# Write-back of the mixture-of-experts tile results to DRAM by indirect DMA in the expert phase

A Trainium2 kernel in raw Bass, reviewed for correctness before it was run.

## The reference

~~~python
import numpy as np
import jax
import jax.numpy as jnp
def _softmax(x, axis=-1):
    return jax.nn.softmax(x, axis=axis)
def _gelu(x):
    return jax.nn.gelu(x, approximate=True)
def _silu(x):
    return jax.nn.silu(x)
def _sigmoid(x):
    return jax.nn.sigmoid(x)
def _layernorm(x, axis=-1, eps=1e-05):
    m = jnp.mean(x, axis=axis, keepdims=True)
    v = jnp.var(x, axis=axis, keepdims=True)
    return (x - m) / jnp.sqrt(v + eps)
def _scatter_add(tgt, idx, src, axis=0):
    return tgt.at[idx].add(src)
def _segment_sum(src, seg, n):
    return jax.ops.segment_sum(src, seg, n)
kernel_name = 'mk_seq_postln_d2_jaxref_r8_7e7147'
def setup_inputs(seed: int=0):
    np.random.seed(seed)
    _w = jnp.asarray
    def _L0_attn_setup():
        import jax, jax.numpy as jnp
        import numpy as np
        N_HEADS = 16
        key = jax.random.key(seed)
        k1, k2, k3 = jax.random.split(key, 3)
        B, T, C = (4, 256, 128)
        x = jax.random.normal(k1, (B, T, C), dtype=jnp.float32)
        w_qkv = jax.random.normal(k2, (C, 3 * C), dtype=jnp.float32) * (1.0 / np.sqrt(C))
        w_out = jax.random.normal(k3, (C, C), dtype=jnp.float32) * (1.0 / np.sqrt(C))
        return {'x': x, 'w_qkv': w_qkv, 'w_out': w_out}
    _L0_attn_in = _L0_attn_setup()
    def _L0_ffn_setup():
        import jax, jax.numpy as jnp
        import numpy as np
        D_IN, D_HID = (128, 512)
        def _ternary(key, shape):
            return jax.random.randint(key, shape, -1, 2).astype(jnp.float32)
        def _tlin(x, w, s):
            return jnp.einsum('bsi,oi->bso', x, w) * s
        key = jax.random.key(seed)
        ks = jax.random.split(key, 12)
        inv = lambda fan: 1.0 / np.sqrt(fan).astype(np.float32)
        return {'x': jax.random.normal(ks[0], (4, 256, D_IN), dtype=jnp.float32), 'w1_w': _ternary(ks[1], (D_HID, D_IN)), 'w1_s': jax.random.uniform(ks[2], (D_HID,), dtype=jnp.float32) * inv(D_IN), 'w2_w': _ternary(ks[3], (D_HID, D_IN)), 'w2_s': jax.random.uniform(ks[4], (D_HID,), dtype=jnp.float32) * inv(D_IN), 'h1_w': _ternary(ks[5], (D_HID, D_HID)), 'h1_s': jax.random.uniform(ks[6], (D_HID,), dtype=jnp.float32) * inv(D_HID), 'h2_w': _ternary(ks[7], (D_HID, D_HID)), 'h2_s': jax.random.uniform(ks[8], (D_HID,), dtype=jnp.float32) * inv(D_HID), 'w3_w': _ternary(ks[9], (D_IN, D_HID)), 'w3_s': jax.random.uniform(ks[10], (D_IN,), dtype=jnp.float32) * inv(D_HID)}
    _L0_ffn_in = _L0_ffn_setup()
    def _L1_attn_setup():
        import jax, jax.numpy as jnp
        import numpy as np
        B, S, DIM = (2, 1024, 128)
        NH, NKV, HD = (16, 4, 64)
        GROUPS = NH // NKV
        CHUNK = 128
        THETA = 10000.0
        def _slopes(h):
            return jnp.asarray([2.0 ** (-8.0 / h * (i + 1)) for i in range(h)], dtype=jnp.float32)
        def _rope_tables(s, d):
            inv = 1.0 / THETA ** (np.arange(0, d, 2, dtype=np.float64) / d)
            freqs = np.outer(np.arange(s, dtype=np.float64), inv)
            emb = np.concatenate([freqs, freqs], axis=-1)
            return (jnp.asarray(np.cos(emb), jnp.float32), jnp.asarray(np.sin(emb), jnp.float32))
        def _apply_rope(x, cos, sin):
            x1, x2 = jnp.split(x, 2, axis=-1)
            rot = jnp.concatenate([-x2, x1], axis=-1)
            return x * cos + rot * sin
        def _lightning_attn(q, k, v, slopes, chunk):
            b, h, s, d = q.shape
            nc = s // chunk
            t = jnp.arange(chunk, dtype=jnp.float32)
            sl = slopes[:, None, None]
            mask = jnp.where(t[:, None] >= t[None, :], jnp.exp(-sl * (t[:, None] - t[None, :])), 0.0)
            q_dec = jnp.exp(-slopes[:, None] * (t + 1.0))[..., None]
            k_dec = jnp.exp(-slopes[:, None] * (chunk - 1.0 - t))[..., None]
            blk_dec = jnp.exp(-slopes * chunk)[None, :, None, None]
            def to_chunks(x):
                return x.reshape(b, h, nc, chunk, d).transpose(2, 0, 1, 3, 4)
            qc, kc, vc = (to_chunks(q), to_chunks(k), to_chunks(v))
            def step(kv, inp):
                qi, ki, vi = inp
                scores = jnp.einsum('bhtd,bhsd->bhts', qi, ki) * mask
                o = jnp.einsum('bhts,bhsd->bhtd', scores, vi) + jnp.einsum('bhtd,bhde->bhte', qi * q_dec, kv)
                kv = blk_dec * kv + jnp.einsum('bhtd,bhte->bhde', ki * k_dec, vi)
                return (kv, o)
            kv0 = jnp.zeros((b, h, d, d), q.dtype)
            _, outs = jax.lax.scan(step, kv0, (qc, kc, vc))
            return outs.transpose(1, 2, 0, 3, 4).reshape(b, h, s, d)
        key = jax.random.key(seed)
        k0, k1, k2, k3, k4 = jax.random.split(key, 5)
        x = jax.random.normal(k0, (B, S, DIM), jnp.float32)
        Wq = jax.random.normal(k1, (NH * HD, DIM), jnp.float32) * 0.02
        Wk = jax.random.normal(k2, (NKV * HD, DIM), jnp.float32) * 0.02
        Wv = jax.random.normal(k3, (NKV * HD, DIM), jnp.float32) * 0.02
        Wo = jax.random.normal(k4, (DIM, NH * HD), jnp.float32) * 0.02
        return {'x': x, 'Wq': Wq, 'Wk': Wk, 'Wv': Wv, 'Wo': Wo}
    _L1_attn_in = _L1_attn_setup()
    def _L1_ffn_setup():
        import jax, jax.numpy as jnp
        import numpy as np
        B, P, D, D_MLP, E, K = (2, 256, 128, 512, 8, 2)
        key = jax.random.key(seed)
        k_x, k_g, k_in, k_out = jax.random.split(key, 4)
        s_in = 1.0 / np.sqrt(D).astype(np.float32)
        s_out = 1.0 / np.sqrt(D_MLP).astype(np.float32)
        return {'x': jax.random.normal(k_x, (B, P, D), dtype=jnp.float32), 'W_gate': jax.random.normal(k_g, (D, E), dtype=jnp.float32) * s_in, 'W_in': jax.random.normal(k_in, (E, D, D_MLP), dtype=jnp.float32) * s_in, 'b_in': jnp.zeros((E, D_MLP), dtype=jnp.float32), 'W_out': jax.random.normal(k_out, (E, D_MLP, D), dtype=jnp.float32) * s_out, 'b_out': jnp.zeros((E, D), dtype=jnp.float32)}
    _L1_ffn_in = _L1_ffn_setup()
    _d = {'L0_attn_x': _L0_attn_in['x'], 'L0_attn_w_qkv': _L0_attn_in['w_qkv'], 'L0_attn_w_out': _L0_attn_in['w_out'], 'L0_ffn_w1_w': _L0_ffn_in['w1_w'], 'L0_ffn_w1_s': _L0_ffn_in['w1_s'], 'L0_ffn_w2_w': _L0_ffn_in['w2_w'], 'L0_ffn_w2_s': _L0_ffn_in['w2_s'], 'L0_ffn_h1_w': _L0_ffn_in['h1_w'], 'L0_ffn_h1_s': _L0_ffn_in['h1_s'], 'L0_ffn_h2_w': _L0_ffn_in['h2_w'], 'L0_ffn_h2_s': _L0_ffn_in['h2_s'], 'L0_ffn_w3_w': _L0_ffn_in['w3_w'], 'L0_ffn_w3_s': _L0_ffn_in['w3_s'], 'L1_attn_Wq': _L1_attn_in['Wq'], 'L1_attn_Wk': _L1_attn_in['Wk'], 'L1_attn_Wv': _L1_attn_in['Wv'], 'L1_attn_Wo': _L1_attn_in['Wo'], 'L1_ffn_W_gate': _L1_ffn_in['W_gate'], 'L1_ffn_W_in': _L1_ffn_in['W_in'], 'L1_ffn_b_in': _L1_ffn_in['b_in'], 'L1_ffn_W_out': _L1_ffn_in['W_out'], 'L1_ffn_b_out': _L1_ffn_in['b_out']}
    _x0 = _d['L0_attn_x']
    _d['L0_attn_x'] = jax.random.normal(jax.random.fold_in(jax.random.key(seed), 1), (4, 1024, 128), dtype=_x0.dtype)
    del _x0
    return _d
def reference(L0_attn_x, L0_attn_w_qkv, L0_attn_w_out, L0_ffn_w1_w, L0_ffn_w1_s, L0_ffn_w2_w, L0_ffn_w2_s, L0_ffn_h1_w, L0_ffn_h1_s, L0_ffn_h2_w, L0_ffn_h2_s, L0_ffn_w3_w, L0_ffn_w3_s, L1_attn_Wq, L1_attn_Wk, L1_attn_Wv, L1_attn_Wo, L1_ffn_W_gate, L1_ffn_W_in, L1_ffn_b_in, L1_ffn_W_out, L1_ffn_b_out):
    def _L0_attn_ref(x, w_qkv, w_out):
        import jax, jax.numpy as jnp
        import numpy as np
        N_HEADS = 16
        B, T, C = x.shape
        H = N_HEADS
        D = C // H
        qkv = x @ w_qkv
        q, k, v = jnp.split(qkv, 3, axis=-1)
        q = q.reshape(B, T, H, D).transpose(0, 2, 1, 3)
        k = k.reshape(B, T, H, D).transpose(0, 2, 1, 3)
        v = v.reshape(B, T, H, D).transpose(0, 2, 1, 3)
        scale = 1.0 / np.sqrt(D)
        scores = jnp.einsum('bhqd,bhkd->bhqk', q, k) * scale
        causal = jnp.tril(jnp.ones((T, T), dtype=bool))
        scores = jnp.where(causal[None, None, :, :], scores, -jnp.inf)
        weights = jax.nn.softmax(scores, axis=-1)
        out = jnp.einsum('bhqk,bhkd->bhqd', weights, v)
        out = out.transpose(0, 2, 1, 3).reshape(B, T, C)
        return out @ w_out
    def _L0_ffn_ref(x, w1_w, w1_s, w2_w, w2_s, h1_w, h1_s, h2_w, h2_s, w3_w, w3_s):
        import jax, jax.numpy as jnp
        import numpy as np
        D_IN, D_HID = (128, 512)
        def _ternary(key, shape):
            return jax.random.randint(key, shape, -1, 2).astype(jnp.float32)
        def _tlin(x, w, s):
            return jnp.einsum('bsi,oi->bso', x, w) * s
        h = jax.nn.silu(_tlin(x, w1_w, w1_s)) * _tlin(x, w2_w, w2_s)
        h = jax.nn.gelu(_tlin(h, h1_w, h1_s), approximate=False)
        h = jax.nn.gelu(_tlin(h, h2_w, h2_s), approximate=False)
        return _tlin(h, w3_w, w3_s)
    def _L1_attn_ref(x, Wq, Wk, Wv, Wo):
        import jax, jax.numpy as jnp
        import numpy as np
        B, S, DIM = (2, 1024, 128)
        NH, NKV, HD = (16, 4, 64)
        GROUPS = NH // NKV
        CHUNK = 128
        THETA = 10000.0
        def _slopes(h):
            return jnp.asarray([2.0 ** (-8.0 / h * (i + 1)) for i in range(h)], dtype=jnp.float32)
        def _rope_tables(s, d):
            inv = 1.0 / THETA ** (np.arange(0, d, 2, dtype=np.float64) / d)
            freqs = np.outer(np.arange(s, dtype=np.float64), inv)
            emb = np.concatenate([freqs, freqs], axis=-1)
            return (jnp.asarray(np.cos(emb), jnp.float32), jnp.asarray(np.sin(emb), jnp.float32))
        def _apply_rope(x, cos, sin):
            x1, x2 = jnp.split(x, 2, axis=-1)
            rot = jnp.concatenate([-x2, x1], axis=-1)
            return x * cos + rot * sin
        def _lightning_attn(q, k, v, slopes, chunk):
            b, h, s, d = q.shape
            nc = s // chunk
            t = jnp.arange(chunk, dtype=jnp.float32)
            sl = slopes[:, None, None]
            mask = jnp.where(t[:, None] >= t[None, :], jnp.exp(-sl * (t[:, None] - t[None, :])), 0.0)
            q_dec = jnp.exp(-slopes[:, None] * (t + 1.0))[..., None]
            k_dec = jnp.exp(-slopes[:, None] * (chunk - 1.0 - t))[..., None]
            blk_dec = jnp.exp(-slopes * chunk)[None, :, None, None]
            def to_chunks(x):
                return x.reshape(b, h, nc, chunk, d).transpose(2, 0, 1, 3, 4)
            qc, kc, vc = (to_chunks(q), to_chunks(k), to_chunks(v))
            def step(kv, inp):
                qi, ki, vi = inp
                scores = jnp.einsum('bhtd,bhsd->bhts', qi, ki) * mask
                o = jnp.einsum('bhts,bhsd->bhtd', scores, vi) + jnp.einsum('bhtd,bhde->bhte', qi * q_dec, kv)
                kv = blk_dec * kv + jnp.einsum('bhtd,bhte->bhde', ki * k_dec, vi)
                return (kv, o)
            kv0 = jnp.zeros((b, h, d, d), q.dtype)
            _, outs = jax.lax.scan(step, kv0, (qc, kc, vc))
            return outs.transpose(1, 2, 0, 3, 4).reshape(b, h, s, d)
        b, s, _ = x.shape
        q = (x @ Wq.T).reshape(b, s, NH, HD).transpose(0, 2, 1, 3)
        k = (x @ Wk.T).reshape(b, s, NKV, HD).transpose(0, 2, 1, 3)
        v = (x @ Wv.T).reshape(b, s, NKV, HD).transpose(0, 2, 1, 3)
        cos, sin = _rope_tables(s, HD)
        q = _apply_rope(q, cos, sin)
        k = _apply_rope(k, cos, sin)
        k = jnp.repeat(k, GROUPS, axis=1)
        v = jnp.repeat(v, GROUPS, axis=1)
        out = _lightning_attn(q, k, v, _slopes(NH), CHUNK)
        out = out.transpose(0, 2, 1, 3).reshape(b, s, NH * HD)
        return out @ Wo.T
    def _L1_ffn_ref(x, W_gate, W_in, b_in, W_out, b_out):
        import jax, jax.numpy as jnp
        import numpy as np
        B, P, D, D_MLP, E, K = (2, 256, 128, 512, 8, 2)
        gate_logits = jnp.einsum('bpd,de->bpe', x, W_gate)
        top_w, top_idx = jax.lax.top_k(gate_logits, K)
        top_w = jax.nn.softmax(top_w, axis=-1)
        combine = jnp.einsum('bpke,bpk->bpe', jax.nn.one_hot(top_idx, E, dtype=x.dtype), top_w)
        out = jnp.zeros_like(x)
        for e in range(E):
            h = jax.nn.gelu(jnp.einsum('bpd,dm->bpm', x, W_in[e]) + b_in[e], approximate=False)
            y = jnp.einsum('bpm,md->bpd', h, W_out[e]) + b_out[e]
            out = out + combine[..., e, None] * y
        return out
    x = L0_attn_x
    x = _layernorm(x + _L0_attn_ref(x, L0_attn_w_qkv, L0_attn_w_out), axis=-1)
    x = _layernorm(x + _L0_ffn_ref(x, L0_ffn_w1_w, L0_ffn_w1_s, L0_ffn_w2_w, L0_ffn_w2_s, L0_ffn_h1_w, L0_ffn_h1_s, L0_ffn_h2_w, L0_ffn_h2_s, L0_ffn_w3_w, L0_ffn_w3_s), axis=-1)
    x = _layernorm(x + _L1_attn_ref(x, L1_attn_Wq, L1_attn_Wk, L1_attn_Wv, L1_attn_Wo), axis=-1)
    x = _layernorm(x + _L1_ffn_ref(x, L1_ffn_W_gate, L1_ffn_W_in, L1_ffn_b_in, L1_ffn_W_out, L1_ffn_b_out), axis=-1)
    return x
_drawn_inputs = setup_inputs
def setup_inputs(seed=0):
    import zlib
    import numpy as np
    out = dict(_drawn_inputs(seed))
    spreads = {'L1_ffn_b_in': (0.0, 0.1), 'L1_ffn_b_out': (0.0, 0.1)}
    factors = {'L0_ffn_w1_w': 3.378,
     'L0_ffn_w1_s': 5.553,
     'L0_ffn_w2_w': 3.269,
     'L0_ffn_w2_s': 5.12,
     'L0_ffn_h1_w': 3.311,
     'L0_ffn_h1_s': 6.304,
     'L0_ffn_h2_w': 3.126,
     'L0_ffn_h2_s': 4.635,
     'L0_ffn_w3_w': 3.45,
     'L0_ffn_w3_s': 5.805}
    for name, (base, spread) in spreads.items():
        noise = np.random.default_rng([zlib.crc32(name.encode()), seed]).standard_normal(out[name].shape)
        drawn = base * np.exp(spread * noise) if base else spread * noise
        out[name] = jnp.asarray(drawn.astype(out[name].dtype))
    for name, factor in factors.items():
        out[name] = (out[name] * factor).astype(out[name].dtype)
    return out
~~~

## The kernel before

This version passed the check below.

Parts that the change does not touch are left out, as marked.

~~~python
from contextlib import ExitStack
import numpy as np
import concourse.bass as bass
from concourse import mybir
F32 = mybir.dt.float32
BF16 = mybir.dt.bfloat16
U32 = mybir.dt.uint32
ALU = mybir.AluOpType
ACT = mybir.ActivationFunctionType
AX = mybir.AxisListType
P = 128
B, T, C = 4, 1024, 128
NT = B * T
EPS = 1e-5
H0, D0 = 16, 8
HQ = 4
NU = B * (H0 // HQ)
KT = T // P
QC = T // 512
PARTS = 3
SROWS = PARTS * PARTS * D0
MROW = 96
SCALE0 = float(D0) ** -0.5
NEG = -1.0e30
NBANK = 3
NSLOT = 12
# ... lines 27 to 44 left out
GROUPS = exp_plan()
NG = len(GROUPS)
STEPS = [s for _, g in GROUPS for s in g]
NS = len(STEPS)
DIAGONAL = [g for g, (_, st) in enumerate(GROUPS) if any(x[2] == x[1] * P for y in st for x in y)]
GROUP_OF = [g for g, (_, steps) in enumerate(GROUPS) for _ in steps]
HALF_GROUP = 1 + max(g for g, (_, st) in enumerate(GROUPS) if any(min(x[1] * P, x[2]) < 512 for y in st for x in y))
FIRST_STEP = [GROUP_OF.index(g) for g in range(NG)]
ITEMS = max_plan()
NI = len(ITEMS) + 1
KEYS_ITEM = min(k for k, (_, _, k0, _) in enumerate(ITEMS) if k0)
HALF_ITEM = min(k for k, (qt, _, _, _) in enumerate(ITEMS) if qt >= 4)
assert NS % NBANK == 0 and NS % NSLOT == 0 and NI % 2 == 0
CHAIN_SLOT = 7
EARLY = 3
PER_GROUP = [HALF_ITEM - EARLY, 3, 2, 2, 2, 2, 3]
# ... lines 61 to 69 left out
HALF = 64
NSTEP = 4
LATE = ["wo0", "w1", "w2", "h12", "w3", "s1", "s2", "sh1", "sh2", "s3", "wq", "wk", "wv", "wo1", "wo1s",
        "mask1", "qdec", "kdec", "bdec", "wgate", "b_in", "iota",
        "before", "token", "region", "upto", "multiples", "number"]
ARENA = 40128
NEAR = 36960
NE, TOPK = 8, 2
REGION = NT + P
NTILE = TOPK * NT // P + NE
ROW = C + 2
XG = 8
assert NTILE % XG == 0
def program(nc, a, out):
    with ExitStack() as ctx:
        def sb(name, shape, dt=F32):
            return ctx.enter_context(nc.sbuf_tensor(name, shape, dt))
        def sem(name):
            return ctx.enter_context(nc.semaphore(name))
        banks = ctx.enter_context(nc.psum_tensor("banks", [P, 8, 512], F32))
        q_parts = nc.dram_tensor("q_parts", [NU, HQ, PARTS * D0, T], BF16, kind="Internal").ap()
        k_parts = nc.dram_tensor("k_parts", [NU, HQ, PARTS * D0, T], BF16, kind="Internal").ap()
        rows = nc.dram_tensor("rows", [NE * REGION + NE * P, ROW], F32, kind="Internal").ap()
        best = nc.dram_tensor("best", [TOPK * NT + 2 * NE * P, C], F32, kind="Internal").ap()
        rest_d = nc.dram_tensor("rest_d", [T // P, P, B, C], F32, kind="Internal").ap()
        att_t = nc.dram_tensor("att_t", [NU, HQ, D0, T], F32, kind="Internal").ap()
        att_s = nc.dram_tensor("att_s", [NU, HQ, D0, T], F32, kind="Internal").ap()
# ... lines 97 to 145 left out
        CST = 3
# ... lines 147 to 185 left out
        NCH = 2 * B
        ONE = 16 * PARTS
        AMONG = {2 * n + 1: n for n in range(4, NCH)}
# ... lines 189 to 244 left out
        NITER = T // P + 2
# ... lines 246 to 248 left out
        reuse = carve(q_all.rearrange("p a b -> p (a b)"), 8 * 512)
        x_g, y_g = reuse([P, XG, ROW]), reuse([P, XG, C])
        x_gT, h_g = reuse([P, 4, P]), reuse([P, 2, 512])
        mv_e, st_e = reuse([P, T // P, B, 2]), reuse([P, T // P, B, 8])
# ... lines 253 to 258 left out
        STEPS_TAB = 16
# ... lines 260 to 274 left out
        s_down, s_y, s_bias = sem("s_down"), sem("s_y"), sem("s_bias")
        s_back = [sem(f"s_back{k}") for k in range(XG)]
        s_rest = sem("s_rest")
        s_parts = [sem(f"s_parts{k}") for k in range(T // P)]
# ... lines 279 to 287 left out
        class Tape:
            def __init__(self, eng, me, it, live, before):
# ... lines 290 to 295 left out
                self.users = [{} for _ in range(8)]
                self.part = None
            def wait(self, need):
                name, ago = (need, 0) if isinstance(need, str) else need
                if ago:
                    if self.before is None:
                        return
                    line, k = self.before.where[name]
# ... lines 304 to 317 left out
            def flush(self):
                if self.null:
# ... lines 320 to 324 left out
                    self.null = 0
            def do(self, who, name, needs, fn, line=None, apart=False):
                line = line or who
                unit = 1 if line == who else 16
                if self.me == who and self.eng is not None:
                    if self.part in self.live:
                        self.flush()
# ... lines 332 to 348 left out
            def bank(self):
                k = len(self.held)
                if k >= 8:
                    need = self.held[k - 8]
                elif self.before is None:
                    need = []
                else:
# ... lines 356 to 374 left out
        def layernorm(tp, tag, need, src, dst, dst_free):
# ... lines 376 to 379 left out
            tp.do("dve", f"var{tag}", [f"aggr{tag}"], lambda: nc.vector.tensor_scalar(
                var[:, :], mv[:, :, 1], EPS, None, ALU.add))
            tp.do("pool", f"rstd{tag}", [f"var{tag}"], lambda: nc.gpsimd.tensor_tensor(
                rstd[:, :], var[:, :], minus_half[:, :], ALU.pow))
# ... lines 384 to 395 left out
        def body(tp):
# ... lines 397 to 437 left out
            def finish(i):
# ... lines 439 to 442 left out
                tp.do("dve", f"rotated{i}", [f"turn_b{i}", f"turn_a{i}_1"], lambda: nc.vector.tensor_tensor(
                    home(i), home(i), swapped[sl], ALU.add))
                for n in ((8, 9) if i == 0 else (2 * i - 2, 2 * i - 1)):
                    tp.where[f"rot{n}"] = tp.where[f"rotated{i}"]
# ... lines 447 to 549 left out
            def attend(n):
# ... lines 551 to 593 left out
                tp.do("dve", f"state{n}", [f"attn{n}", f"grow{n}"], lambda: last(nc.vector.scalar_tensor_tensor(
                    out=state[:, 2 * pr:2 * pr + 2, blk, :], in0=state[:, 2 * pr:2 * pr + 2, blk, :],
                    scalar=late["bdec"][:, blk:blk + 1], in1=both[:, :, D1 * blk:D1 * blk + D1],
                    op0=ALU.mult, op1=ALU.add) for blk in range(8)))
                for k, bk, fr in grown:
                    tp.free(k, f"state{n}")
            def project1(pr):
# ... lines 601 to 604 left out
                tp.do("dve", f"res3_{pr}", [f"y{pr}", ("norm2", 1)], lambda: nc.vector.tensor_tensor(
                    res[:, 2 * pr:2 * pr + 2, :], bk[:, 0:2 * P].rearrange("p (b c) -> p b c", b=2),
                    x2[:, 2 * pr:2 * pr + 2, :], ALU.add))
                tp.free(k, f"res3_{pr}")
            tp.skip_bank()
# ... lines 610 to 644 left out
            tp.do("dve", "res1", ["outproj", "x_in"], lambda: nc.vector.tensor_tensor(
                x_in, bk.rearrange("p (b c) -> p b c", b=B), x_in, ALU.add))
            tp.free(k, "res1")
            layernorm(tp, 1, "res1", x_in, x_in, [])
            if tp.eng is not None and isinstance(it, int) and it == 0:
                prepare(tp.me)
            def choose():
# ... lines 652 to 670 left out
                tp.do("dve", "denom", ["exp"], lambda: nc.vector.tensor_scalar(
                    wgt[:, 0, :], wgt[:, 1, :], 1.0, None, ALU.add))
                tp.do("dve", "first", ["denom"], lambda: nc.vector.reciprocal(wgt[:, 0, :], wgt[:, 0, :]))
                tp.do("dve", "second", ["first"], lambda: nc.vector.tensor_tensor(
                    wgt[:, 1, :], wgt[:, 1, :], wgt[:, 0, :], ALU.mult))
            def route():
                k, bk, fr = tp.bank()
                def count():
                    flat = chosen.rearrange("p g e -> p (g e)")
                    n = (TOPK * B + 1) * NE
                    ins = nc.tensor.matmul(bk[:, 0:n], below, flat, start=True, stop=False, skip_group_check=True)
                    for g in range(1, TOPK * B + 1):
                        ins = nc.tensor.matmul(bk[:, NE * g:n], ones, flat[:, 0:n - NE * g], start=False,
                                               stop=(g == TOPK * B), skip_group_check=True)
                    return ins
                tp.do("pe", "count", ["onehot"] + fr, count)
                tp.do("dve", "place", ["count", ("base", 1)], lambda: nc.vector.tensor_tensor(
                    place, bk[:, 0:(TOPK * B + 1) * NE].rearrange("p (g e) -> p g e", e=NE),
                    base.rearrange("p (o e) -> p o e", o=1).to_broadcast([P, TOPK * B + 1, NE]), ALU.add))
                tp.free(k, "place")
                tp.do("dve", "own", ["place"], lambda: nc.vector.tensor_tensor(
                    own, place[:, 0:TOPK * B, :], chosen[:, 0:TOPK * B, :], ALU.mult))
                tp.do("dve", "base", ["place"], lambda: nc.vector.tensor_copy(base, place[:, TOPK * B, :]))
                tp.do("dve", "slotf", ["own"], lambda: nc.vector.tensor_reduce(slotf, own, AX.X, ALU.add))
                tp.do("dve", "slot", ["slotf", ("scatter7", 1)], lambda: nc.vector.tensor_copy(sent, slotf))
                tp.do("dve", "next_token", [("token", 1)], lambda: nc.vector.tensor_scalar(
                    late["token"][:, :], late["token"][:, :], float(P), None, ALU.add))
                tp.do("dve", "token", ["next_token"], lambda: nc.vector.tensor_copy(
                    x3_rows[:, :, :, C].bitcast(U32), late["token"][:, :].rearrange("p (r b) -> p r b", r=TOPK)))
                tp.do("dve", "weight", ["second"], lambda: nc.vector.tensor_copy(x3_rows[:, :, :, C + 1], wgt))
            tp.part = "front"
            tile2(2)
            tp.part = "rear"
            turned(tp, 3, x3, x3T, [("gate", 1), "up_b3"])
            tp.part = "front"
            tile2(3)
            tp.part = "rear"
            choose()
            tp.part = "pre"
            turned(tp, 1, x_in, x1T, ["gate", "up_b3"])
            tp.part = "front"
            k, bk, fr = tp.bank()
            tp.do("pe", "down0", ["gelu2_3"] + fr, lambda: last(mms(
                [(bk[:, t * P:(t + 1) * P], hid[0][:, kk, t * P:(t + 1) * P], late["w3"][:, kk, :])
                 for kk in range(4)]) for t in range(B)))
            tp.do("dve", "res2", ["down0", "norm3"], lambda: nc.vector.tensor_tensor(
                res, bk.rearrange("p (b c) -> p b c", b=B), x1, ALU.add))
            tp.free(k, "res2")
            tp.part = "front"
            layernorm(tp, 2, "res2", res, x2, ["turn2"])
            tp.part = "rear"
            route()
            for g in range(TOPK * B):
                tp.do("pool", f"scatter{g}", ["slot", "weight", "x3_again"], lambda: nc.gpsimd.indirect_dma_start(
                    out=rows, out_offset=bass.IndirectOffsetOnAxis(sent[:, g:g + 1], 0),
                    in_=x3_rows[:, g // B, g % B, :], in_offset=None), line="scat", apart=(g == 0))
            tp.pad_banks()
        def prepare(me):
            if me == "pool":
                nc.gpsimd.memset(chosen.rearrange("p g e -> p (g e)"), 0.0).then_inc(s_init, 1)
                nc.gpsimd.memset(ones, 1.0).then_inc(s_init, 1)
                nc.gpsimd.memset(state.rearrange("p b i d -> p (b i d)"), 0.0).then_inc(s_init, 1)
            if me == "dve":
                nc.vector.tensor_copy(below, late["before"][:, :]).then_inc(s_init, 1)
                nc.vector.tensor_copy(base, late["region"][:, :]).then_inc(s_init, 1)
            if me == "sp":
                nc.sync.dma_start(w_in[:, :, 0:512], a["w_in"].rearrange("e p m -> p e m")).then_inc(s_experts, 16)
                nc.sync.dma_start(w_in[:, :, 512:512 + C], a["b_dn"]).then_inc(s_experts, 16)
        def rear(e, me):
            left = {"pe": [(s_pv, NG * NU), (s_out0, 4), (s_cst, CST + 1)],
                    "act": [(s_exp, NS * NU), (s_ta, QC * NU), (s_x1T0, 2)],
                    "dve": [(s_itc, NI * NU), (s_ln0, 14)],
                    "pool": [(s_va, NU), (s_pow0, 2)],
                    "sp": [(s_late, 16 * len(LATE))]}
            for s, v in left[me]:
                e.wait_ge(s, v)
            e.sem_inc(s_off, 1)
            if me == "sp":
                e.wait_ge(s_ta, QC * NU)
                for h in range(HQ):
                    for to, at in ((att_t, 32 * h), (att_s, 32 * h + D0)):
                        e.dma_start(to[NU - 1, h, :, 512:T], ta[at:at + D0, 1, :]).then_inc(s_att_end, 16)
            e.wait_ge(s_off, 5)
            dry = Tape(None, me, 0, {"pre", "front", "rear"}, None)
            body(dry)
            def run(it, live):
                tp = Tape(e, me, it, live, dry)
                body(tp)
                tp.flush()
            run(0, set())
            run(1, {"pre", "front"})
            e.wait_ge(s_init, 15)
            for s, v in [(s_att_end, 1)] + [(s_att[q], NU - q) for q in range(QC)]:
                e.wait_ge(s, 16 * 2 * HQ * v)
            with e.Fori(2, NITER - 2) as it:
                run(it, {"pre", "front", "rear"})
            run(NITER - 2, {"front", "rear"})
            if me == "sp":
                e.wait_ge(s_line["pe"], (NITER - 2) * dry.count["pe"] + dry.where["hid2_3"][1])
                e.dma_start(w_dn, a["w_dn"].rearrange("e p m c -> p e (m c)")).then_inc(s_experts, 16)
            run(NITER - 1, {"rear"})
            experts(e, me)
        def experts(e, me):
            if me == "dve":
                tile_table()
            if me in ("sp", "act"):
                e.wait_ge(s_tab, 1)
                for g in range(NE):
                    if g % 2 == (me == "act"):
                        r = e.value_load(table[0:1, 2 * NTILE + g:2 * NTILE + g + 1], min_val=0,
                                         max_val=NE * REGION - P)
                        e.dma_start(rows[bass.ds(r, P), :], a["padding"][g * P:(g + 1) * P, :]).then_inc(s_pad, 16)
            if me in ("sp", "dve"):
                e.wait_ge(s_tab, STEPS_TAB)
            if me == "sp":
                e.wait_ge(s_pad, 16 * 2 * NE)
            left = {"sp": [(s_line["scat"], 16 * TOPK * B * (NITER - 2))], "act": [(s_line["out"], 16 * NITER)]}
            for s, v in left.get(me, []):
                e.wait_ge(s, v)
            e.sem_inc(s_off, 1)
            e.wait_ge(s_off, 10)
            if me in ("pe", "act"):
                e.wait_ge(s_tab, STEPS_TAB)
            if me in ("pe", "dve"):
                e.wait_ge(s_experts, 48)
            def at(j):
                return table[0:1, j:j + 1] if isinstance(j, int) else table[0:1, bass.ds(j, 1)]
            def expert_of(j):
                return e.value_load(at(j), min_val=0, max_val=NE - 1)
            def wait(s, v):
                if not isinstance(v, int) or v > 0:
                    e.wait_ge(s, v)
            def load(J, k):
                r = e.value_load(at(NTILE + XG * J + k), min_val=0, max_val=NE * REGION + NE * P - P)
                wait(s_back[k], 16 * J)
                e.dma_start(x_g[:, k, :], rows[bass.ds(r, P), :]).then_inc(s_xg[k], 16)
            def turn(J, k):
                e.wait_ge(s_xg[k], 16 * (J + 1))
                wait(s_xt, XG * J + k - 1)
                nc.tensor.transpose(banks[:, k % 2, 0:P], x_g[:, k, 0:C], ident[:, :]).then_inc(s_tp, 1)
            def up(J, k):
                e.wait_ge(s_xt, XG * J + k + 1)
                e.wait_ge(s_w1, XG * J + k + 1)
                wait(s_gelu, XG * J + k - 1)
                for m in range(4):
                    ins = nc.tensor.matmul(banks[:, 2 + k % 2, m * P:(m + 1) * P],
                                           w_now[:, k % 4, m * P:(m + 1) * P],
                                           x_gT[:, k % 4, :], start=True, stop=True, skip_group_check=True)
                ins.then_inc(s_up, 1)
            def down(J, k):
                x = expert_of(XG * J + k)
                e.wait_ge(s_gelu, XG * J + k + 1)
                wait(s_y, XG * J + k - 1)
                mms([(banks[:, 4 + k % 2, 0:P], h_g[:, k % 2, m * P:(m + 1) * P],
                      w_dn[:, bass.ds(x, 1), m * P:(m + 1) * P].rearrange("p o m -> p (o m)"))
                     for m in range(4)]).then_inc(s_down, 1)
            def gelu(J, k):
                x = expert_of(XG * J + k)
                e.wait_ge(s_up, XG * J + k + 1)
                wait(s_down, XG * J + k - 1)
                for m in range(4):
                    ins = nc.scalar.activation(h_g[:, k % 2, m * P:(m + 1) * P], banks[:, 2 + k % 2, m * P:(m + 1) * P],
                                               ACT.Gelu, bias=b_in[:, bass.ds(x, 1), m])
                ins.then_inc(s_gelu, 1)
            def take_x(J, k):
                e.wait_ge(s_tp, XG * J + k + 1)
                wait(s_up, XG * J + k - 3)
                nc.vector.tensor_copy(x_gT[:, k % 4, :], banks[:, k % 2, 0:P]).then_inc(s_xt, 1)
            def take_w(J, k):
                x = expert_of(XG * J + k)
                wait(s_up, XG * J + k - 3)
                wait(s_bias, XG * J + k - 3)
                nc.vector.tensor_copy(w_now[:, k % 4, :], w_in[:, bass.ds(x, 1), :].rearrange("p o m -> p (o m)"))\
                    .then_inc(s_w1, 1)
            def take_y(J, k):
                e.wait_ge(s_down, XG * J + k + 1)
                e.wait_ge(s_bias, XG * J + k + 1)
                wait(s_back[k], 16 * J)
                nc.vector.scalar_tensor_tensor(out=y_g[:, k, :], in0=banks[:, 4 + k % 2, 0:P],
                                               scalar=x_g[:, k, C + 1:C + 2], in1=bias[:, k % 2, :],
                                               op0=ALU.mult, op1=ALU.add).then_inc(s_y, 1)
            def weigh(J, k):
                e.wait_ge(s_xg[k], 16 * (J + 1))
                e.wait_ge(s_w1, XG * J + k + 1)
                wait(s_y, XG * J + k - 1)
                nc.vector.tensor_scalar(bias[:, k % 2, :], w_now[:, k % 4, 512:512 + C], x_g[:, k, C + 1:C + 2], None, ALU.mult).then_inc(s_bias, 1)
            def back(J, k):
                e.wait_ge(s_y, XG * J + k + 1)
                e.sem_inc(s_hold, 1)
                nc.gpsimd.indirect_dma_start(
                    out=best, out_offset=bass.IndirectOffsetOnAxis(x_g[:, k, C:C + 1].bitcast(U32), 0),
                    in_=y_g[:, k, :], in_offset=None).then_inc(s_back[k], 16)
            chain = {"sp": [(load, 0)], "pe": [(turn, 3), (up, 1), (down, 0)], "act": [(gelu, 0)],
                     "dve": [(take_x, 3), (take_w, 2), (weigh, 1), (take_y, 0)], "pool": [(back, 0)]}[me]
            NJ = NTILE // XG
            for fn, ahead in chain:
                for k in range(ahead):
                    fn(0, k)
            def tiles(J, final):
                for k in range(XG):
                    for fn, ahead in chain:
                        if k + ahead < XG:
                            fn(J, k + ahead)
                        elif not final:
                            fn(J + 1, k + ahead - XG)
            tiles(0, False)
            if me == "sp":
                for c in range(T // P):
                    e.dma_start(parts[c][0], rest_d[c]).then_inc(s_rest, 16)
            with e.Fori(1, NJ - 1) as J:
                tiles(J, False)
            tiles(NJ - 1, True)
            NC = T // P
            if me == "sp":
                for k in range(XG):
                    e.wait_ge(s_back[k], 16 * NJ)
            for c in range(NC):
                total, one, two = parts[c]
                if me == "sp":
                    for r, dst in enumerate((one, two)):
                        e.dma_start(dst, best_v[r, c]).then_inc(s_parts[c], 16)
                if me == "pool":
                    e.wait_ge(s_parts[c], 32)
                    nc.gpsimd.tensor_tensor(one, one, two, ALU.add).then_inc(s_both, 1)
                if me == "dve":
                    if c == 0:
                        e.wait_ge(s_rest, 16 * NC)
                    e.wait_ge(s_both, c + 1)
                    nc.vector.tensor_tensor(total, total, one, ALU.add).then_inc(s_d, 1)
                    e.wait_ge(s_d, 3 * c + 1)
                    for t in range(B):
                        ins = nc.vector.bn_stats(st_e[:, c, t, 0:6], total[:, t, :])
                    ins.then_inc(s_d, 1)
                    e.wait_ge(s_d, 3 * c + 2)
                    for t in range(B):
                        ins = nc.vector.bn_aggr(mv_e[:, c, t, :], st_e[:, c, t, 0:6])
                    ins.then_inc(s_d, 1)
                    e.wait_ge(s_d, 3 * c + 3)
                    nc.vector.tensor_scalar(var_e[:, c, :], mv_e[:, c, :, 1], EPS, None, ALU.add).then_inc(s_var4, 1)
                    nc.vector.tensor_scalar(less_e[:, c, :], mv_e[:, c, :, 0], -1.0, None, ALU.mult).then_inc(s_var4, 1)
                def scales(c):
                    e.wait_ge(s_var4, 2 * c + 2)
                    nc.gpsimd.tensor_tensor(rstd_e[:, c, :], var_e[:, c, :], minus_half[:, :], ALU.pow)\
                        .then_inc(s_rstd4, 1)
                    e.wait_ge(s_rstd4, 2 * c + 1)
                    nc.gpsimd.tensor_tensor(less_e[:, c, :], less_e[:, c, :], rstd_e[:, c, :], ALU.mult)\
                        .then_inc(s_rstd4, 1)
                if me == "pool":
                    for k in ([c - 1] if c else []) + ([c] if c == NC - 1 else []):
                        scales(k)
                if me == "act":
                    e.wait_ge(s_rstd4, 2 * c + 2)
                    for t in range(B):
                        ins = nc.scalar.activation(one[:, t, :], total[:, t, :], ACT.Identity,
                                                   bias=less_e[:, c, t:t + 1], scale=rstd_e[:, c, t:t + 1])
                    ins.then_inc(s_norm, 1)
                    e.wait_ge(s_norm, c + 1)
                    e.dma_start(out_v[c], one).then_inc(s_out, 16)
            if me == "act":
                e.wait_ge(s_out, 16 * NC)
        def tile_table():
            n = [0]
            def step(ins):
                ins.then_inc(s_tab, 1)
                n[0] += 1
                if n[0] < STEPS_TAB:
                    nc.vector.wait_ge(s_tab, n[0])
            v = nc.vector
            def wide(x, m):
                return x.rearrange("p (o e) -> p o e", o=1).to_broadcast([P, m, x.shape[1]])
            def deep(x, m):
                return x.rearrange("p (e o) -> p e o", o=1).to_broadcast([P, x.shape[1], m])
            step(v.tensor_copy(table[:, 2 * NTILE:2 * NTILE + NE], base))
            step(v.tensor_tensor(t_count, base, late["region"][:, :], ALU.subtract))
            step(v.tensor_tensor(t_cmp, deep(t_count, T * B // P), wide(late["multiples"], NE), ALU.is_gt))
            step(v.tensor_reduce(t_tiles, t_cmp, AX.X, ALU.add))
            step(v.tensor_tensor(t_sq, late["upto"][:, :, :], wide(t_tiles, NE), ALU.mult))
            step(v.tensor_reduce(t_cum, t_sq, AX.X, ALU.add))
            step(v.tensor_tensor(t_ge, wide(t_cum, NTILE), deep(late["number"], NE), ALU.is_le))
            step(v.tensor_reduce(t_expert, t_ge, AX.X, ALU.add))
            step(v.tensor_tensor(t_ge, t_ge, wide(t_tiles, NTILE), ALU.mult))
            step(v.tensor_reduce(t_skip, t_ge, AX.X, ALU.add))
            step(v.tensor_tensor(t_skip, late["number"][:, :], t_skip, ALU.subtract))
            step(v.tensor_scalar(t_skip, t_skip, float(P), None, ALU.mult))
            step(v.scalar_tensor_tensor(out=t_row, in0=t_expert, scalar=float(REGION), in1=t_skip,
                                        op0=ALU.mult, op1=ALU.add))
            step(v.tensor_scalar(t_expert, t_expert, float(NE - 1), None, ALU.min))
            step(v.tensor_copy(table[:, 0:NTILE], t_expert))
            step(v.tensor_copy(table[:, NTILE:2 * NTILE], t_row))
            assert n[0] == STEPS_TAB
        @block.sync
        def _(e):
            e.dma_start(wqkv[:, :], a["w_qkv"]).then_inc(s_wq, 16)
            def tokens(n):
                e.dma_start(xT[:, n, :], a["xT"][:, n * 512:(n + 1) * 512]).then_inc(s_xT[n], 16)
            for n in range(2):
                tokens(n)
            for dst, src in ((ident[:, :], a["ident"]), (pe_[:, 0, 0:P], a["mask_qk"]), (pe_[:, 1, 0:P], a["mask_kq"])):
                e.dma_start(dst, src).then_inc(s_w, 16)
            for n in range(2, NCH):
                tokens(n)
            def store_k(n):
                e.wait_ge(s_q2, 2 * n + 2)
                e.wait_ge(s_q3, 2 * n + 2)
                for r in range(PARTS):
                    e.dma_start(k_dst[0, r, :, :, n * 512:(n + 1) * 512], qk3[n][1][:, r, :]).then_inc(s_sk[n], 16)
            def stacks(u, p, half):
                cols = slice(512 * half, 512 * half + 512)
                n = PARTS * D0
                for r in range(PARTS):
                    turn = r * D0
                    for at, lo, hi in ((0, turn, n), (n - turn, 0, turn))[:2 if r else 1]:
                        e.dma_start(sq[p][r * n + at:r * n + at + hi - lo, :, cols],
                                    q_parts[u, :, lo:hi, cols].rearrange("h r t -> r h t"))\
                            .then_inc(s_st[p][half], 16)
                for r in range(PARTS):
                    e.dma_start(sk[p][r * n:r * n + n, :, cols], k_parts[u, :, :, cols].rearrange("h r t -> r h t"))\
                        .then_inc(s_st[p][2 * half], 16)
            def max_rows(u, p):
                e.wait_ge(s_itc, NI * (u + 1))
                for h in range(HQ):
                    e.dma_start(sq[p][MROW:MROW + PARTS, h, :], mrows[h * PARTS:(h + 1) * PARTS, :])\
                        .then_inc(s_mrow, 16)
            for n in range(2):
                store_k(n)
            e.wait_ge(s_init, 9)
            for half in range(2):
                e.wait_ge(s_sc[half], ONE)
                e.wait_ge(s_sk[half], ONE)
                stacks(0, 0, half)
            for half in range(2):
                stacks(1, 1, half)
            max_rows(0, 0)
            for n in LATE:
                e.dma_start(late[n][:], a[n]).then_inc(s_late, 16)
            for g in range(NE):
                e.dma_start(rows[NE * REGION + g * P:NE * REGION + (g + 1) * P, :],
                            a["padding"][(NE + g) * P:(NE + g + 1) * P, :]).then_inc(s_pad, 16)
            for p in range(2):
                e.wait_ge(s_sc[p], ONE * (2 * B - 1))
            def weighted(v, qc):
                e.wait_ge(s_ta, QC * v + qc + 1)
                for h in range(HQ):
                    for to, at in ((att_t, 32 * h), (att_s, 32 * h + D0)):
                        e.dma_start(to[v, h, :, qc * 512:(qc + 1) * 512], ta[at:at + D0, qc, :])\
                            .then_inc(s_att[qc], 16)
            def unit(u, p, first, last, i):
                more = not (isinstance(u, int) and u >= NU - 2)
                if not first:
                    weighted(u - 1, 1)
                if last:
                    first_in(slice(0, B - 1), s_in0, NU - 1)
                weighted(u, 0)
                if last:
                    first_in(slice(B - 1, B), s_in1, NU)
                if more:
                    e.wait_ge(s_qk, NS * u + FIRST_STEP[HALF_GROUP])
                    stacks(u + 2, p, 0)
                if not last:
                    max_rows(u + 1, 1 - p)
                if more:
                    e.wait_ge(s_qk, NS * (u + 1))
                    stacks(u + 2, p, 1)
            def first_in(b, s_in, done):
                e.wait_ge(s_att[0], 16 * 2 * HQ * done)
                e.dma_start(sum_c[:, b, :], sum_v[:, b, 0:P]).then_inc(s_in, 16)
                e.dma_start(att_c[:, b, :], att_v[:, b, 0:P]).then_inc(s_in, 16)
                e.dma_start(x_in[:, b, :], x_v[0][:, b, :]).then_inc(s_in, 16)
            units(e, unit)
            rear(e, 'sp')
        @block.tensor
        def _(e):
            e.wait_ge(s_wq, 16)
            def bank_free(n, i):
                if n >= 2:
                    n_, i_ = proj_before(n, i)
                    if i_ < 2:
# ... lines 1048 to 1065 left out
            def columns4(dst, lhs, rhs, start, stop):
# ... lines 1067 to 1069 left out
                return ins
            def item(u, p, k, i=None):
                qt, hs, k0, n = ITEMS[k]
                if k == 0:
# ... lines 1074 to 1236 left out
        def _(e):
# ... lines 1238 to 1272 left out
            def chain(u):
# ... lines 1274 to 1277 left out
                e.wait_ge(s_m, 5 * u + 1)
                nc.vector.tensor_scalar(m3[:, :, :, 0], mm, -1.0, None, ALU.mult).then_inc(s_m, 1)
                e.wait_ge(s_m, 5 * u + 2)
                nc.vector.scalar_tensor_tensor(out=mr, in0=mm, scalar=-1.0, in1=m3[:, :, :, 0],
# ... lines 1282 to 1314 left out
            def first_norm(lo, hi, s_in, n):
# ... lines 1316 to 1321 left out
                nc.vector.tensor_tensor(x_in[:, bs, :], pair[0][:, 0, lo * P:hi * P].rearrange("p (b c) -> p b c", c=P),
                                        x_in[:, bs, :], ALU.add).then_inc(s_ln0, 1)
                e.wait_ge(s_ln0, n + 3)
                for b in range(lo, hi):
# ... lines 1326 to 1331 left out
                e.wait_ge(s_ln0, n + 5)
                nc.vector.tensor_scalar(var[:, bs], mv[:, bs, 1], EPS, None, ALU.add).then_inc(s_ln0, 1)
                e.wait_ge(s_pow0, 1 if lo == 0 else 2)
                for b in range(lo, hi):
# ... lines 1336 to 1410 left out
def layouts(x):
# ... lines 1412 to 1430 left out
    ang = np.concatenate([ang, ang], axis=1).T
    sign = np.where(np.arange(D1) < D1 // 2, -1.0, 1.0)[:, None]
    a["cos"] = np.tile(np.cos(ang), (2, 1)).astype(f32)
    a["sin"] = np.tile((np.sin(ang) * sign).reshape(D1, T // P, 1, P), (2, 1, 2, 1)).reshape(P, 2 * T).astype(f32)
    slope = np.array([2.0 ** (-8.0 / H1 * (i + 1)) for i in range(H1)], f32).astype(np.float64)
    a["wo1s"] = np.roll(a["wo1"], D1, axis=0)
    t = np.arange(HALF, dtype=np.float64)
    gap = t[None, :] - t[:, None]
    heads = np.array([4 * (2 * kp + g) + i for g in range(2) for kp in range(2) for i in range(4)])
    a["mask1"] = np.tile(np.stack([np.where(gap >= 0, np.exp(-slope[h] * np.maximum(gap, 0)), 0.0) for h in heads], 1)
                         .reshape(HALF, H1 * HALF), (2, 1)).astype(f32)
    a["qdec"] = np.exp(-slope[order][:, :, None] * (t + 1.0)).repeat(D1, 1).transpose(1, 0, 2).astype(f32)
    a["kdec"] = np.tile(np.exp(-slope[None, :] * (HALF - 1.0 - t)[:, None]), (2, 1)).astype(f32)
    a["bdec"] = np.exp(-slope[order] * HALF).repeat(D1, 1).T.astype(f32)
# ... lines 1445 to 1449 left out
    p = np.arange(P)
    a["before"] = (p[:, None] < p[None, :]).astype(f32)
    group = np.arange(TOPK * B)
    a["token"] = ((group // B) * NT + (group % B) * T - P + p[:, None]).astype(f32)
    a["region"] = np.broadcast_to(REGION * np.arange(NE, dtype=f32), (P, NE))
    a["upto"] = np.broadcast_to(np.tril(np.ones((NE, NE), f32)), (P, NE, NE))
# ... lines 1456 to 1462 left out
    a["ident"] = eye
    upper = np.where(np.arange(P)[:, None] >= np.arange(P)[None, :], 0.0, NEG)
    a["mask_qk"] = upper.astype(f32)
    a["mask_kq"] = upper.T.astype(f32)
    return {k: np.ascontiguousarray(v) for k, v in a.items()}
def kernel(**inputs):
# ... lines 1469 to 1472 left out
    aps = {k: nc.dram_tensor(f"in_{k}", v.shape, mybir.dt.from_np(v.dtype), kind="ExternalInput").ap()
           for k, v in arrays.items()}
    out = nc.dram_tensor("out_0", (B, T, C), F32, kind="ExternalOutput").ap()
# ... lines 1476 to 1479 left out
~~~

## The change

Each expert tile ends with a scatter of its 128 weighted output rows into the DRAM buffer `best`, at the row index carried in column `C` of the gathered tile. The change makes this scatter an accumulating one, with `compute_op=ALU.add`, so that a row is added to its destination instead of replacing it. The DMA stays on the GpSimd queue, which supports accumulation, and the semaphore protocol and the closing sum of the two top-k parts are unchanged.

~~~diff
--- before.py
+++ after.py
@@ -858,9 +858,9 @@
                 e.wait_ge(s_y, XG * J + k + 1)
                 e.sem_inc(s_hold, 1)
                 nc.gpsimd.indirect_dma_start(
                     out=best, out_offset=bass.IndirectOffsetOnAxis(x_g[:, k, C:C + 1].bitcast(U32), 0),
-                    in_=y_g[:, k, :], in_offset=None).then_inc(s_back[k], 16)
+                    in_=y_g[:, k, :], in_offset=None, compute_op=ALU.add).then_inc(s_back[k], 16)
             chain = {"sp": [(load, 0)], "pe": [(turn, 3), (up, 1), (down, 0)], "act": [(gelu, 0)],
                      "dve": [(take_x, 3), (take_w, 2), (weigh, 1), (take_y, 0)], "pool": [(back, 0)]}[me]
             NJ = NTILE // XG
             for fn, ahead in chain:
~~~

## The check

The check is the build for the chip, then a run in the instruction-level simulator with its race detector on. The run must end, and the outputs must be finite and agree with the reference within bounds. The ways it can end:

A. it passes
B. a data race: two accesses to the same memory (SBUF, PSUM or DRAM) that nothing orders, a PSUM bank conflict among them
C. a semaphore race: a wait that different increments can meet, or an increment or clear that is not ordered with a wait and can change what the wait sees
D. deadlock or hang: instructions wait on each other for ever, whether the build finds the cycle, the simulator stops, or the run times out
E. NaN or inf turns up in an output or on the way
F. wrong values: finite, but they differ from the reference by more than the check allows
G. a read of memory that was never written or still holds another tile's data, or an access out of bounds
H. the build refuses the kernel: no space, an operand or instruction that the hardware rules do not allow, or a check of the builder such as low-precision accumulation
I. the chip stops the program with an error

## The review, before the run

The change turns `back` from a store into a read-modify-write of `best`. What matters is therefore what `best` holds beforehand, whether two accumulates can meet on one row, and whether completion is still counted correctly.

**Contents of `best` before the first add (least trusted).** The buffer is `nc.dram_tensor("best", [TOPK * NT + 2 * NE * P, C], F32, kind="Internal")`, which is 8192 + 2048 = 10240 rows of 128 floats.
- In the code shown, its only writer is `back`.
- The sync program fills `rows` from `a["padding"]`, loads the `LATE` constants and writes `att_t` and `att_s`. It never writes `best`.
- `prepare` clears `chosen` and `state` and sets `ones`, all on chip.
- A plain scatter needed no clearing, because each row was written once and read later. The diff adds no zero fill.
- The parts left out are the same as before the change, when nothing needed one.

The first add to a row therefore reads DRAM that was never written. The simulator fills such memory with NaN, and NaN + y is NaN.

**Where it goes.** Rows 0 to 8191 are the real (rank, token) rows. After the loop, sync issues `e.dma_start(dst, best_v[r, c])` for both ranks and every `c`. GpSimd then does `one + two`, and VectorE does `total + one`. `bn_stats` and `bn_aggr` mix the row, and the `Identity` activation writes `one`, which a DMA stores to `out_v[c]`. Nothing masks a NaN, so all 4096 output tokens would be NaN. Even with NaN kept out, the add could only reproduce the old store if `best` held zeros.

**Duplicate destinations.** The Trainium skill's page "DMA: Bandwidth & Descriptors" says a repeated index in one accumulating scatter loses addends, and that overlapping accumulates can lose writes.
- `token` is `(group // B) * NT + (group % B) * T - P + p`, advanced by 128 each iteration. It gives each (rank, token) its own row.
- The 2 * NE * P = 2048 extra rows match the 2048 padding rows, half behind each expert's filled rows and half in the spare tiles. At least 64 of the 72 tiles are used, so at most 8 spare tiles exist, which matches NE.
- Each destination is therefore named once, provided the hidden padding layout is distinct. The old store needs no more than that to keep real rows intact.

**Race detector on `best`.** Up to eight scatters are in flight, one per `k`. They were already in flight as unordered writes and passed. The final padding writes into `rows` are likewise issued on `s_tab` without waiting for the last scatters. Passing with those suggests that actual rows are compared, not whole tensors. With distinct rows the added destination read creates no new pair. Some risk remains if the detector treats accumulates more coarsely.

**Reads after the scatter.** Sync waits `e.wait_ge(s_back[k], 16 * NJ)` for every `k`, with NJ = 72 / 8 = 9. Each semaphore ends at 9 * 16 = 144, so all adds have landed before `best_v` is read. Safe.

**Slot reuse.** `load(J, k)` and `take_y(J, k)` wait `s_back[k]` at 16 * J before rewriting `x_g[:, k]` and `y_g[:, k]`. Only one DMA per semaphore is in flight. The increment of 16 is unchanged. Safe.

**Source ready.** `back` waits `s_y` at XG * J + k + 1, which `take_y` increments once per tile. Safe.

**Rules.** The queue is GpSimd, and source and destination are both F32, so there is no cast. Accumulation belongs on this queue, and 128 elements per row is modest. A build refusal is unlikely.

**Deadlock and PSUM.** No wait, bank or engine order changes.

**How it would show.** The cause is a read of unwritten DRAM. With the fill described, the adder makes a NaN rather than stopping the run, so a non-finite value is the more likely first report. An explicit unwritten-read refusal is the second choice. A zero-filled DRAM would let it pass.

A 8%, B 6%, C 1%, D 1%, E 65%, F 4%, G 12%, H 2%, I 1%.

Forecast: E.

## The result

The version produced NaN or inf.

~~~text
NonfiniteError: best has 65536 nan elements, 100%
~~~

## Why

**The fault.** `best` is declared as `nc.dram_tensor("best", [TOPK * NT + 2 * NE * P, C], F32, kind="Internal")`. That is 8192 + 2048 = 10240 rows of 128 floats. Among the lines printed, only the scatter in `back` writes it. With a plain scatter this was enough, because each row was written before it was read. The change adds `compute_op=ALU.add` to that scatter. Now it reads the old row, adds the row of `y_g`, and writes the sum. Nothing in those lines gives the rows a first value, so the first add to each row takes unwritten DRAM as an operand.

**How the message comes about.** The simulator fills memory that was never written with NaN. For each destination row the scatter computes NaN + y, which is NaN, whatever the finite `y_g` holds. Each (rank, token) pair has its own row, by the arithmetic of `a["token"]` and its step of `float(P)`, so each real row receives one add and stays NaN.

The number in the message helps to place the report. One scatter moves 128 × 128 = 16384 elements, and the whole tensor has 10240 × 128 = 1310720. Neither is 65536. A block of the final stage does fit. The loop over `total[:, t, :]` for `t in range(B)` and the shape `[T // P, P, B, C]` of `rest_d` make one block 128 × 4 × 128 = 65536 elements. So the report most likely arises at the load `e.dma_start(dst, best_v[r, c]).then_inc(s_parts[c], 16)`, on one block of `best` in which every element is NaN. This is an inference from the size; the message names no instruction and no `r` or `c`.

That load is ordered after the scatters by `e.wait_ge(s_back[k], 16 * NJ)` for every `k`, with NJ = 72 / 8 = 9, hence 144 per semaphore. By the lines printed, then, it is not an early read. The same load passed in the version before, where the only difference was the missing `compute_op`.

**The repair.** No separate repair is shown. The smallest one removes the argument, so that the line again ends `in_=y_g[:, k, :], in_offset=None).then_inc(s_back[k], 16)`. That is exactly the kernel before the change, which passed the check. It cures the fault and does not merely silence the check: a store does not read its destination, so the first contents of `best` no longer matter.

Keeping the add would need a zero fill of at least the real rows of `best`, finished and ordered before the first `back`. This is not run. It would give nothing in return, because each real row receives a single addend and the two ranks are still summed by `nc.gpsimd.tensor_tensor(one, one, two, ALU.add)`.

The semaphores `s_back`, `s_y` and `s_hold` and the slot waits in `load` and `take_y` have nothing to do with it.

**What is not settled.** The run does not show which block was reported. It does not show whether an accumulating indirect DMA in this form would pass every other check once `best` were cleared.

## On a chip

The fault would do harm on a chip too: each result row would be the sum of `y_g` and whatever bytes `best` held, so the output would be wrong unless they happened to be zero or negligibly small. That the accumulate reads its destination is stated by the Trainium skill, "DMA: Bandwidth & Descriptors"; that nothing fills `best` first rests on the code printed. What HBM holds at launch is stated nowhere shown, and the certain NaN belongs to the simulator's fill.

## The review in hindsight

The review named the cause and the right letter. The deciding step was to ask what the destination holds before the first add and to look for every writer: "In the code shown, its only writer is `back`." It then closed the gap left by the omitted lines with the argument that a plain scatter had needed no clearing, so nothing there had reason to supply one. It also separated NaN from an explicit refusal of unwritten reads by the simulator's fill.

One point could have been sharper. The review followed the NaN through `bn_stats` to `out_v[c]` and spoke of the output tokens. The report came earlier, on `best` itself, and by its 65536 elements most likely at the closing block load. The case also covers a NaN on the way, so a report at a read of `best`, before the output, was within what it forecast.

## What to carry to other kernels

When a store is turned into an accumulate, its destination becomes an input. List every write to that buffer and find the one that gives each element its first value, ordered before the first add. A float32 scratch DRAM buffer that only a store fills has no such value, and in the simulator the sum is NaN. Check also that destination indices are unique within one DMA and that no other DMA in flight touches the same rows, since the DMA page says that duplicates in an accumulating scatter lose addends and that a write landing between an accumulate's read and its write is lost.
